# Macaron FFN–attention–FFN kernel in raw Bass: ordering of PSUM bank reuse in the TensorE tail after the head loop

A Trainium2 kernel in raw Bass, reviewed for correctness before it was run.

## The reference

~~~python
import numpy as np
import jax
import jax.numpy as jnp
def _softmax(x, axis=-1):
    return jax.nn.softmax(x, axis=axis)
def _gelu(x):
    return jax.nn.gelu(x, approximate=True)
def _silu(x):
    return jax.nn.silu(x)
def _sigmoid(x):
    return jax.nn.sigmoid(x)
def _layernorm(x, axis=-1, eps=1e-05):
    m = jnp.mean(x, axis=axis, keepdims=True)
    v = jnp.var(x, axis=axis, keepdims=True)
    return (x - m) / jnp.sqrt(v + eps)
def _scatter_add(tgt, idx, src, axis=0):
    return tgt.at[idx].add(src)
def _segment_sum(src, seg, n):
    return jax.ops.segment_sum(src, seg, n)
kernel_name = 'mk_macaron_d1_jaxref_r8_6b26a0'
def setup_inputs(seed: int=0):
    np.random.seed(seed)
    _w = jnp.asarray
    def _L0_attn_setup():
        import jax, jax.numpy as jnp
        import numpy as np
        HEADS = 8
        BLOCK = 32
        key = jax.random.key(seed)
        ks = jax.random.split(key, 4)
        b, n, d, f = (4, 512, 128, 128)
        x = jax.random.normal(ks[0], (b, n, d), dtype=jnp.float32)
        w_qkv = jax.random.normal(ks[1], (3 * d, d), dtype=jnp.float32) * d ** (-0.5)
        w_out = jax.random.normal(ks[2], (d, d), dtype=jnp.float32) * d ** (-0.5)
        b_out = jnp.zeros((d,), dtype=jnp.float32)
        proj = jax.random.normal(ks[3], (HEADS, d // HEADS, f), dtype=jnp.float32) * (d // HEADS) ** (-0.5)
        return {'x': x, 'w_qkv': w_qkv, 'w_out': w_out, 'b_out': b_out, 'proj': proj}
    _L0_attn_in = _L0_attn_setup()
    def _L0_ffn_setup():
        import jax, jax.numpy as jnp
        import numpy as np
        HIDDEN = 128
        INTER = 512
        key = jax.random.key(seed)
        k1, k2, k3, k4, k5 = jax.random.split(key, 5)
        hidden_states = jax.random.normal(k1, (4, 256, HIDDEN), dtype=jnp.float32)
        W1 = jax.random.normal(k2, (HIDDEN, INTER), dtype=jnp.float32) * (1.0 / np.sqrt(HIDDEN))
        b1 = jax.random.normal(k3, (INTER,), dtype=jnp.float32) * 0.02
        W2 = jax.random.normal(k4, (INTER, HIDDEN), dtype=jnp.float32) * (1.0 / np.sqrt(INTER))
        b2 = jax.random.normal(k5, (HIDDEN,), dtype=jnp.float32) * 0.02
        return {'hidden_states': hidden_states, 'W1': W1, 'b1': b1, 'W2': W2, 'b2': b2}
    _L0_ffn_in = _L0_ffn_setup()
    _d = {'L0_attn_x': _L0_attn_in['x'], 'L0_attn_w_qkv': _L0_attn_in['w_qkv'], 'L0_attn_w_out': _L0_attn_in['w_out'], 'L0_attn_b_out': _L0_attn_in['b_out'], 'L0_attn_proj': _L0_attn_in['proj'], 'L0_ffn_W1': _L0_ffn_in['W1'], 'L0_ffn_b1': _L0_ffn_in['b1'], 'L0_ffn_W2': _L0_ffn_in['W2'], 'L0_ffn_b2': _L0_ffn_in['b2']}
    _x0 = _d['L0_attn_x']
    _d['L0_attn_x'] = jax.random.normal(jax.random.fold_in(jax.random.key(seed), 1), (4, 512, 128), dtype=_x0.dtype)
    del _x0
    return _d
def reference(L0_attn_x, L0_attn_w_qkv, L0_attn_w_out, L0_attn_b_out, L0_attn_proj, L0_ffn_W1, L0_ffn_b1, L0_ffn_W2, L0_ffn_b2):
    def _L0_attn_ref(x, w_qkv, w_out, b_out, proj):
        import jax, jax.numpy as jnp
        import numpy as np
        HEADS = 8
        BLOCK = 32
        b, n, d = x.shape
        h = HEADS
        hd = d // h
        nb = n // BLOCK
        qkv = x @ w_qkv.T
        q, k, v = jnp.split(qkv, 3, axis=-1)
        def to_blocks(t):
            return t.reshape(b, n, h, hd).transpose(0, 2, 1, 3).reshape(b, h, nb, BLOCK, hd)
        q, k, v = (to_blocks(q), to_blocks(k), to_blocks(v))
        qp = jax.nn.elu(jnp.einsum('bhcsd,hdf->bhcsf', q, proj)) + 1.0
        kp = jax.nn.elu(jnp.einsum('bhcsd,hdf->bhcsf', k, proj)) + 1.0
        kv = jnp.einsum('bhcsf,bhcsd->bhcfd', kp, v)
        num = jnp.einsum('bhcsf,bhcfd->bhcsd', qp, kv)
        ksum = kp.sum(axis=3)
        z = 1.0 / (jnp.einsum('bhcsf,bhcf->bhcs', qp, ksum) + 1e-08)
        out = num * z[..., None]
        out = out.reshape(b, h, n, hd).transpose(0, 2, 1, 3).reshape(b, n, d)
        return out @ w_out.T + b_out
    def _L0_ffn_ref(hidden_states, W1, b1, W2, b2):
        import jax, jax.numpy as jnp
        import numpy as np
        HIDDEN = 128
        INTER = 512
        h = jax.nn.relu(jnp.einsum('bsh,hi->bsi', hidden_states, W1) + b1)
        return jnp.einsum('bsi,ih->bsh', h, W2) + b2
    x = L0_attn_x
    x = x + 0.5 * _L0_ffn_ref(_layernorm(x, axis=-1), L0_ffn_W1, L0_ffn_b1, L0_ffn_W2, L0_ffn_b2)
    x = x + _L0_attn_ref(_layernorm(x, axis=-1), L0_attn_w_qkv, L0_attn_w_out, L0_attn_b_out, L0_attn_proj)
    x = x + 0.5 * _L0_ffn_ref(_layernorm(x, axis=-1), L0_ffn_W1, L0_ffn_b1, L0_ffn_W2, L0_ffn_b2)
    return x
_drawn_inputs = setup_inputs
def setup_inputs(seed=0):
    import zlib
    import numpy as np
    out = dict(_drawn_inputs(seed))
    spreads = {'L0_attn_b_out': (0.0, 0.1)}
    factors = {'L0_attn_proj': 4.806, 'L0_ffn_b1': 5.173, 'L0_ffn_b2': 3.11}
    for name, (base, spread) in spreads.items():
        noise = np.random.default_rng([zlib.crc32(name.encode()), seed]).standard_normal(out[name].shape)
        drawn = base * np.exp(spread * noise) if base else spread * noise
        out[name] = jnp.asarray(drawn.astype(out[name].dtype))
    for name, factor in factors.items():
        out[name] = (out[name] * factor).astype(out[name].dtype)
    return out
~~~

## The kernel before

This version failed with a data race:

~~~text
PsumBankConflict: PSUM bank conflict (core 0): Activation READ(G0) and the earlier PE WRITE(G0) both use PSUM bank 5, partitions 0-31, and nothing orders them: the earlier instruction is PE instruction #983 and engine Activation is only synchronized with PE instructions through #971. Two engines may not access one 2048-byte PSUM bank within the same 32-partition quadrant at the same time, reads included and whether or not their bytes overlap (here partitions 0-127 on PE and 0-127 on Activation): the bank is one single-ported RAM per partition and the hardware does not arbitrate. On trn2 the NEFF runs to completion and NRT reports TRAINIUM_NC_ERROR_TYPE_PSUM_COLLISION (NRT_EXEC_COMPLETED_WITH_ERR, code 1004), a colliding read can return corrupted data and a colliding Activation or DVE write is mostly dropped; measured for every pairing of a PE write, an Activation read or write and a DVE read or write in one block, clean across quadrants and across banks. Order the two with a semaphore wait, or put them on different banks. (neuron-cc's scheduler fences such pairs, in a pass concourse does not run; Tile serializes the accesses to each PSUM bank.)
Prior Instruction I-1334 :  PE Matmult out=[dt.float32@G0_set+128:[[512, 128], [1, 128]]] in=[dt.float32@w2_set:[[512, 128], [1, 128]], dt.float32@hidden1_set+128:[[2048, 128], [1, 128]]] start_tensor_calc=False stop_tensor_calc=False tile_size=(128, 128) tile_position=(0, 0) 
[cut]
~~~

~~~python
from contextlib import ExitStack
import concourse.bass as bass
from concourse import mybir
F32 = mybir.dt.float32
F32R = mybir.dt.float32r
ALU = mybir.AluOpType
ACT = mybir.ActivationFunctionType
P = 128
D = 128
INTER = 512
NI = INTER // P
HEADS = 8
HD = D // HEADS
F = 128
BLOCK = 32
NB = P // BLOCK
VW = HD + 1
HALF = HEADS // 2
TERMS = 4
HI_HI, LO_HI, HI_LO, ONE = range(TERMS)
KROWS = TERMS * HD
FEAT_BUFS = 3
EPS = 1e-5
Z_EPS = 1e-8
TILES = (4, 4, 4, 4)
NC = len(TILES)
FIRST = tuple(sum(TILES[:c]) for c in range(NC))
NT = max(TILES)
ALL = sum(TILES)
CHUNK = NT * P
def macaron_kernel(nc, x, w_qkv, w_out, b_out, proj, W1, b1, W2, b2, out):
    x_tiles = x.rearrange("b n d -> (b n) d").rearrange("(t p) d -> p t d", p=P)
    out_tiles = out.rearrange("b n d -> (b n) d").rearrange("(t p) d -> p t d", p=P)
    with ExitStack() as ctx:
        def sb(name, shape, dt=F32):
            return ctx.enter_context(nc.sbuf_tensor(name, shape, dt))
        def sem(name):
            return ctx.enter_context(nc.semaphore(name))
        w1 = sb("w1", [P, INTER])
        w1_hi = sb("w1_hi", [P, INTER], F32R)
        w1_lo = sb("w1_lo", [P, INTER], F32R)
        w2 = sb("w2", [P, NI, D])
        wqkv_rows = sb("wqkv_rows", [P, 3, D])
        wqk = sb("wqk", [P, 2, D])
        wv_out = sb("wv_out", [P, 2, D])
        wout_rows = sb("wout_rows", [P, D])
        proj_rows = sb("proj_rows", [P, HEADS, F])
        proj_round = sb("proj_round", [P, HEADS, F], F32R)
        proj_packed = sb("proj_packed", [P, HEADS, F], F32R)
        minus_hi_lo = sb("minus_hi_lo", [P, 1])
        own_block = sb("own_block", [P, NB])
        b1_rows = sb("b1_rows", [NI, P])
        b1_cols = sb("b1_cols", [P, NI])
        b2_bc = sb("b2_bc", [P, D])
        b2_half = sb("b2_half", [P, D])
        bout_bc = sb("bout_bc", [P, D])
        ident = sb("ident", [P, P])
        minus_half = sb("minus_half", [P, NT])
        minus_one = sb("minus_one", [P, 1])
        sixteenth = sb("sixteenth", [P // TERMS, CHUNK])
        x_in = sb("x_in", [P, ALL, D])
        x_b2 = sb("x_b2", [P, ALL, D])
        x1_bout = sb("x1_bout", [P, ALL, D])
        x2_b2 = sb("x2_b2", [P, ALL, D])
        x1 = sb("x1", [P, NT, D])
        x2 = sb("x2", [P, NT, D])
        x3 = sb("x3", [P, 2, NT, D])
        stats = [sb(f"stats{k}", [P, NT, 6]) for k in range(3)]
        gap = [sb(f"gap{k}", [P, NT]) for k in range(3)]
        gap_sq = [sb(f"gap_sq{k}", [P, NT]) for k in range(3)]
        both = [sb(f"both{k}", [P, NT, 2]) for k in range(3)]
        spread = [sb(f"spread{k}", [P, NT]) for k in range(3)]
        mean = [sb(f"mean{k}", [P, NT]) for k in range(3)]
        var_eps = [sb(f"var_eps{k}", [P, NT]) for k in range(3)]
        rstd = [sb(f"rstd{k}", [P, NT]) for k in range(3)]
        xn = [sb(f"xn{k}", [P, NT, D]) for k in range(3)]
        xnT_hi = {0: sb("xnT_hi0", [P, CHUNK], F32R), 2: sb("xnT_hi2", [P, CHUNK], F32R)}
        xnT_lo = {0: sb("xnT_lo0", [P, CHUNK], F32R), 2: sb("xnT_lo2", [P, CHUNK], F32R)}
        xnT1 = sb("xnT1", [P, CHUNK])
        hidden = [sb(f"hidden{f}", [P, NI, CHUNK]) for f in range(2)]
        qk_hi = sb("qk_hi", [P, 2, CHUNK], F32R)
        qk_lo = sb("qk_lo", [P, 2, CHUNK], F32R)
        qk_packed = sb("qk_packed", [P, 2, HEADS, CHUNK], F32R)
        expo = sb("expo", [P, 2, 2, CHUNK])
        feat = sb("feat", [P, FEAT_BUFS, 2, CHUNK])
        scores_sb = sb("scores_sb", [P, 2, NT, BLOCK])
        v_rows = sb("v_rows", [P, NT, HEADS, VW])
        v_blocks = sb("v_blocks", [P, 2, NT, HEADS, NB, VW])
        z = sb("z", [P, 2, HALF, NB])
        z_inv = sb("z_inv", [P, 2, HALF, NB])
        attn = sb("attn", [P, NB, HEADS, HD])
        attnT = sb("attnT", [P, NT, NB, BLOCK])
        wide = [ctx.enter_context(nc.psum_tensor(f"wide{i}", [P, 2, 512], F32)) for i in range(2)]
        SO = ctx.enter_context(nc.psum_tensor("SO", [P, 512], F32))[:, :]
        GA, GB, GC = [ctx.enter_context(nc.psum_tensor(f"G{i}", [P, 512], F32))[:, :] for i in range(3)]
        S = SO[:, 0:NT * BLOCK]
        O = SO[:, P:P + HALF * NB * VW]
        W0A, W0B, W1A, W1B = wide[0][:, 0, :], wide[0][:, 1, :], wide[1][:, 0, :], wide[1][:, 1, :]
        w_loaded = [sem(f"w_loaded{i}") for i in range(8)]
        x_loaded = [sem(f"x_loaded{c}") for c in range(NC)]
        ones_moved = sem("ones_moved")
        qk_moved = [sem(f"qk_moved{g}") for g in range(2)]
        stored = sem("stored")
        pool_set = sem("pool_set")
        rows_set = sem("rows_set")
        ident_set = sem("ident_set")
        masks_set = sem("masks_set")
        w1_hi_ready = sem("w1_hi_ready")
        w1_lo_ready = sem("w1_lo_ready")
        w_turned = sem("w_turned")
        b1_turned = sem("b1_turned")
        b1_ready = sem("b1_ready")
        wqk_ready = sem("wqk_ready")
        wv_ready = sem("wv_ready")
        minus_one_set = sem("minus_one_set")
        proj_rounded = sem("proj_rounded")
        proj_ready = sem("proj_ready")
        turned = [sem(f"turned{k}") for k in range(3)]
        hidden_sum = [sem(f"hidden_sum{f}") for f in range(2)]
        hidden_ready = [sem(f"hidden_ready{f}") for f in range(2)]
        y_sum = [sem(f"y_sum{f}") for f in range(2)]
        qk_sum = sem("qk_sum")
        v_sum = sem("v_sum")
        v_ready = sem("v_ready")
        v_spread = sem("v_spread")
        feat_sum = sem("feat_sum")
        exp_done = sem("exp_done")
        feat_ready = sem("feat_ready")
        scored = sem("scored")
        scores_out = sem("scores_out")
        mixed = sem("mixed")
        z_part = sem("z_part")
        attn_ready = sem("attn_ready")
        attn_turned = sem("attn_turned")
        attnT_ready = sem("attnT_ready")
        out_sum = sem("out_sum")
        stat_part = [sem(f"stat_part{k}") for k in range(3)]
        rstd_ready = [sem(f"rstd_ready{k}") for k in range(3)]
        xn_ready = [sem(f"xn_ready{k}") for k in range(3)]
        xn_hi = [sem(f"xn_hi{k}") for k in range(3)]
        xn_lo = {0: sem("xn_lo0"), 2: sem("xn_lo2")}
        x1_ready = sem("x1_ready")
        x2_ready = sem("x2_ready")
        x3_ready = sem("x3_ready")
        qk_hi_ready = sem("qk_hi_ready")
        qk_lo_ready = sem("qk_lo_ready")
        b2_half_ready = sem("b2_half_ready")
        x_b2_ready = sem("x_b2_ready")
        x1_bout_ready = sem("x1_bout_ready")
        x2_b2_ready = sem("x2_b2_ready")
        W_W1, W_QKV, W_B1, W_W2, W_PROJ, W_OUT, W_BOUT, W_B2 = range(8)
        def wait(eng, semaphore, count):
            if count > 0:
                eng.wait_ge(semaphore, count)
        def rows(c):
            return slice(FIRST[c], FIRST[c] + TILES[c])
        def tokens(c):
            return slice(0, TILES[c] * P)
        block = ctx.enter_context(nc.Block())
        @block.sync
        def _(sp):
            def move_qk(c):
                def spread_rows(source, g, term):
                    sp.dma_start(qk_packed[term::TERMS, c % 2, g * HALF:(g + 1) * HALF, tokens(c)].bitcast(F32),
                                 source[:, g, tokens(c)].bitcast(F32)).then_inc(qk_moved[g], 16)
                wait(sp, feat_sum, HEADS * (c - 1))
                for g in range(2):
                    wait(sp, qk_hi_ready, 2 * c + g + 1)
                    spread_rows(qk_hi, g, HI_HI)
                    spread_rows(qk_hi, g, HI_LO)
                    wait(sp, qk_lo_ready, 2 * c + g + 1)
                    spread_rows(qk_lo, g, LO_HI)
            def store(c):
                wait(sp, x3_ready, c + 1)
                sp.dma_start(out_tiles[:, rows(c), :], x3[:, c % 2, 0:TILES[c], :]).then_inc(stored, 16)
            def load_x(c):
                sp.dma_start(x_in[:, rows(c), :], x_tiles[:, rows(c), :]).then_inc(x_loaded[c], 16)
            def load_proj(half):
                for term in (HI_HI, LO_HI, HI_LO):
                    first = half * KROWS + term
                    sp.dma_start(proj_rows[first:(half + 1) * KROWS:TERMS, :, :],
                                 proj.rearrange("h d f -> d h f")).then_inc(w_loaded[W_PROJ], 16)
            def move_ones(slot):
                sp.dma_start(qk_packed[ONE::TERMS, slot, :, :].bitcast(F32),
                             sixteenth[:, :].rearrange("p (a n) -> p a n", a=1).broadcast_to([P // TERMS, HEADS, CHUNK])
                             ).then_inc(ones_moved, 16)
            load_x(0)
            sp.dma_start(w1[:, :], W1).then_inc(w_loaded[W_W1], 16)
            sp.dma_start(wqkv_rows[:, :, :], w_qkv.rearrange("(s r) d -> r s d", s=3)).then_inc(w_loaded[W_QKV], 16)
            sp.dma_start(w2[:, :, :], W2.rearrange("(i p) d -> p i d", p=P)).then_inc(w_loaded[W_W2], 16)
            load_x(1)
            sp.dma_start(b2_bc[:, :], b2.rearrange("(a d) -> a d", a=1).broadcast_to([P, D])).then_inc(w_loaded[W_B2], 16)
            sp.dma_start(wout_rows[:, :], w_out).then_inc(w_loaded[W_OUT], 16)
            sp.wait_ge(rows_set, 1)
            load_proj(0)
            load_proj(1)
            sp.wait_ge(pool_set, 3)
            move_ones(0)
            for c in range(2, NC):
                load_x(c)
            sp.dma_start(bout_bc[:, :], b_out.rearrange("(a d) -> a d", a=1).broadcast_to([P, D])).then_inc(w_loaded[W_BOUT], 16)
            move_qk(0)
            move_ones(1)
            for c in range(NC):
                if c >= 2:
                    store(c - 2)
                if c + 1 < NC:
                    move_qk(c + 1)
            store(NC - 2)
            store(NC - 1)
            sp.wait_ge(stored, 16 * NC)
        @block.tensor
        def _(pe):
            def turn_normed(k, c, bank):
                for t in range(TILES[c]):
                    wait(pe, xn_ready[k], FIRST[c] + t + 1)
                    mm = pe.transpose(bank[:, t * P:(t + 1) * P], xn[k][:, t, :], ident[:, :])
                mm.then_inc(turned[k], 1)
            def ffn_up(f, c, i, bank):
                k, cols, bank = 2 * f, slice(i * P, (i + 1) * P), bank[:, tokens(c)]
                if i == 0:
                    wait(pe, xn_lo[k], c + 1)
                pe.matmul(bank, w1_hi[:, cols], xnT_hi[k][:, tokens(c)], start=True, stop=False)
                pe.matmul(bank, w1_lo[:, cols], xnT_hi[k][:, tokens(c)], start=False, stop=False)
                pe.matmul(bank, w1_hi[:, cols], xnT_lo[k][:, tokens(c)], start=False, stop=True).then_inc(hidden_sum[f], 1)
            def ffn_down(f, c, i, bank):
                wait(pe, hidden_ready[f], NI * c + i + 1)
                for t in range(TILES[c]):
                    mm = pe.matmul(bank[:, t * D:(t + 1) * D], hidden[f][:, i, t * P:(t + 1) * P], w2[:, i, :],
                                   start=(i == 0 and t == 0), stop=(i == NI - 1 and t == TILES[c] - 1))
                if i == NI - 1:
                    mm.then_inc(y_sum[f], 1)
            def qk_product(c, g, bank):
                wait(pe, xn_hi[1], c + 1)
                pe.matmul(bank[:, tokens(c)], wqk[:, g, :], xnT1[:, tokens(c)], start=True, stop=True).then_inc(qk_sum, 1)
            def v_product(c, bank):
                for t in range(TILES[c]):
                    mm = pe.matmul(bank[:, t * D:(t + 1) * D], xnT1[:, t * P:(t + 1) * P], wv_out[:, 0, :],
                                   start=True, stop=True)
                mm.then_inc(v_sum, 1)
            def feature_product(n):
                c, h = divmod(n, HEADS)
                if h % HALF == 0:
                    wait(pe, qk_moved[h // HALF], 3 * 16 * (c + 1))
                for s in range(2):
                    krows = slice(s * KROWS, (s + 1) * KROWS)
                    mm = pe.matmul(wide[n % 2][:, s, tokens(c)], proj_packed[krows, h, :],
                                   qk_packed[krows, c % 2, h, tokens(c)], start=True, stop=True)
                mm.then_inc(feat_sum, 1)
            def score(n):
                c = n // HEADS
                wait(pe, feat_ready, n + 1)
                for t in range(TILES[c]):
                    for j in range(NB):
                        tok = slice(t * P + j * BLOCK, t * P + (j + 1) * BLOCK)
                        mm = pe.matmul(S[j * BLOCK:(j + 1) * BLOCK, t * BLOCK:(t + 1) * BLOCK],
                                       feat[:, n % FEAT_BUFS, 1, tok], feat[:, n % FEAT_BUFS, 0, tok],
                                       start=True, stop=True)
                mm.then_inc(scored, 1)
            def mix(n):
                c, h = divmod(n, HEADS)
                wait(pe, scores_out, n + 1)
                if h == 0:
                    wait(pe, v_spread, c + 1)
                if h % HALF == 0:
                    wait(pe, attn_ready, n // HALF)
                col = (h % HALF) * NB * VW
                for t in range(TILES[c]):
                    mm = pe.matmul(O[t * BLOCK:(t + 1) * BLOCK, col:col + NB * VW], scores_sb[:, n % 2, t, :],
                                   v_blocks[:, c % 2, t, h, :, :].rearrange("p j w -> p (j w)"),
                                   start=True, stop=True)
                mm.then_inc(mixed, 1)
            def turn_attn(c, bank):
                q = TILES[c] * BLOCK
                wait(pe, attn_ready, 2 * c + 2)
                for j in range(NB):
                    mm = pe.transpose(bank[:, j * q:(j + 1) * q],
                                      attn[0:q, j, :, :].rearrange("p h d -> p (h d)"), ident[0:q, 0:q])
                mm.then_inc(attn_turned, 1)
            def out_product(c, bank):
                wait(pe, attnT_ready, c + 1)
                for t in range(TILES[c]):
                    mm = pe.matmul(bank[:, t * D:(t + 1) * D],
                                   attnT[:, t, :, :].rearrange("p j q -> p (j q)"), wv_out[:, 1, :],
                                   start=True, stop=True)
                mm.then_inc(out_sum, 1)
            def fill(c, s):
                new, mid, old, older = c + 2 < NC, c + 1 < NC, c >= 1, c >= 2
                if s == 0:
                    if older:
                        wait(pe, hidden_ready[1], NI * (c - 2) + 2)
                        ffn_down(1, c - 2, 0, GA)
                        ffn_down(1, c - 2, 1, GA)
                    if new:
                        if older:
                            wait(pe, hidden_ready[1], NI * (c - 1))
                        else:
                            wait(pe, x1_ready, c + 2)
                        turn_normed(0, c + 2, GB)
                elif s == 1:
                    if older:
                        ffn_down(1, c - 2, 2, GA)
                        ffn_down(1, c - 2, 3, GA)
                    if old:
                        if older:
                            wait(pe, hidden_ready[1], NI * (c - 2) + 3)
                        else:
                            wait(pe, hidden_ready[0], NI * (c + 2))
                        turn_attn(c - 1, GC)
                elif s == 2:
                    if mid:
                        if new:
                            wait(pe, xn_lo[0], c + 3)
                        else:
                            wait(pe, hidden_ready[1], NI * (c - 1))
                        turn_normed(1, c + 1, GB)
                    if old:
                        out_product(c - 1, GC)
                    if new:
                        if older:
                            wait(pe, x3_ready, c - 1)
                        elif old:
                            wait(pe, v_ready, c + 1)
                        else:
                            wait(pe, hidden_ready[0], NI * 2)
                        ffn_up(0, c + 2, 0, GA)
                elif s == 3:
                    if mid:
                        qk_product(c + 1, 0, GB)
                        wait(pe, hidden_ready[0], NI * 2)
                        wait(pe, x2_ready, c)
                        qk_product(c + 1, 1, GC)
                    if new:
                        wait(pe, hidden_ready[0], NI * (c + 2) + 1)
                        ffn_up(0, c + 2, 1, GA)
                elif s == 4:
                    if mid:
                        if new:
                            wait(pe, hidden_ready[0], NI * (c + 2) + 2)
                        else:
                            wait(pe, x3_ready, c - 1)
                        v_product(c + 1, GA)
                    if new:
                        wait(pe, qk_lo_ready, 2 * (c + 1) + 1)
                        ffn_up(0, c + 2, 2, GB)
                        wait(pe, qk_lo_ready, 2 * (c + 1) + 2)
                        ffn_up(0, c + 2, 3, GC)
                elif s == 5:
                    if old:
                        if mid:
                            wait(pe, v_ready, c + 2)
                        else:
                            wait(pe, x3_ready, c - 1)
                        turn_normed(2, c - 1, GA)
                    if new:
                        wait(pe, hidden_ready[0], NI * (c + 2) + 3)
                        ffn_down(0, c + 2, 0, GB)
                        ffn_down(0, c + 2, 1, GB)
                elif s == 6:
                    if new:
                        ffn_down(0, c + 2, 2, GB)
                        ffn_down(0, c + 2, 3, GB)
                    if old:
                        if new:
                            wait(pe, hidden_ready[0], NI * (c + 3))
                        elif mid:
                            wait(pe, qk_lo_ready, 2 * (c + 1) + 2)
                        ffn_up(1, c - 1, 0, GC)
                elif s == 7:
                    if old:
                        ffn_up(1, c - 1, 1, GA)
                        wait(pe, hidden_ready[1], NI * (c - 1) + 1)
                        ffn_up(1, c - 1, 2, GC)
                        if new:
                            wait(pe, x1_ready, c + 3)
                        elif mid:
                            wait(pe, qk_lo_ready, 2 * (c + 1) + 1)
                        else:
                            wait(pe, hidden_ready[1], NI * (c - 1))
                        ffn_up(1, c - 1, 3, GB)
            pe.wait_ge(ident_set, 1)
            pe.wait_ge(w_loaded[W_B1], 16)
            pe.transpose(SO[:, 0:NI], b1_rows[:, :], ident[0:NI, 0:NI]).then_inc(b1_turned, 1)
            turn_normed(0, 0, GA)
            pe.wait_ge(w_loaded[W_QKV], 16)
            for s in range(3):
                pe.transpose(W1A[:, s * D:(s + 1) * D], wqkv_rows[:, s, :], ident[:, :])
            pe.wait_ge(w_loaded[W_OUT], 16)
            pe.transpose(W1A[:, 3 * D:4 * D], wout_rows[:, :], ident[:, :]).then_inc(w_turned, 1)
            pe.wait_ge(w1_lo_ready, 1)
            for i, bank in enumerate((W0A, W0B, GB, GC)):
                ffn_up(0, 0, i, bank)
            pe.wait_ge(w_loaded[W_W2], 16)
            for i in range(NI):
                ffn_down(0, 0, i, W1B)
            pe.wait_ge(b1_ready, 1)
            turn_normed(0, 1, SO)
            ffn_up(0, 1, 0, W0A)
            ffn_up(0, 1, 1, W0B)
            ffn_up(0, 1, 2, GC)
            ffn_up(0, 1, 3, GA)
            turn_normed(1, 0, GB)
            pe.wait_ge(wqk_ready, 2)
            pe.wait_ge(wv_ready, 1)
            qk_product(0, 0, W1A)
            pe.wait_ge(x1_ready, 1)
            qk_product(0, 1, W1B)
            v_product(0, SO)
            for i in range(NI):
                ffn_down(0, 1, i, GB)
            pe.wait_ge(proj_ready, 1)
            pe.wait_ge(ones_moved, 16)
            feature_product(0)
            pe.wait_ge(qk_lo_ready, 2)
            feature_product(1)
            pe.wait_ge(v_ready, 1)
            for n in range(HEADS * NC):
                c, h = divmod(n, HEADS)
                if n:
                    mix(n - 1)
                score(n)
                if n + 2 < HEADS * NC:
                    if n + 2 == HEADS:
                        pe.wait_ge(ones_moved, 32)
                    feature_product(n + 2)
                fill(c, h)
            mix(HEADS * NC - 1)
            for i in range(NI):
                ffn_down(1, NC - 2, i, GA)
            turn_attn(NC - 1, GC)
            out_product(NC - 1, SO)
            turn_normed(2, NC - 1, GB)
            for i, bank in enumerate((W0A, W0B, W1A, W1B)):
                ffn_up(1, NC - 1, i, bank)
            for i in range(NI):
                ffn_down(1, NC - 1, i, GC)
        @block.scalar
        def _(act):
            def normed_hi(k, c, bank):
                wait(act, turned[k], c + 1)
                nc.scalar.copy(xnT_hi[k][:, tokens(c)], bank[:, tokens(c)]).then_inc(xn_hi[k], 1)
            def normed_copy(c, bank):
                wait(act, turned[1], c + 1)
                nc.scalar.copy(xnT1[:, tokens(c)], bank[:, tokens(c)]).then_inc(xn_hi[1], 1)
            def relu(f, c, i, bank):
                wait(act, hidden_sum[f], NI * c + i + 1)
                nc.scalar.activation(hidden[f][:, i, tokens(c)], bank[:, tokens(c)], ACT.Relu,
                                     bias=b1_cols[:, i:i + 1]).then_inc(hidden_ready[f], 1)
            def qk_hi_copy(c, g, bank):
                wait(act, qk_sum, 2 * c + g + 1)
                wait(act, qk_moved[g], 3 * 16 * c)
                nc.scalar.copy(qk_hi[:, g, tokens(c)], bank[:, tokens(c)]).then_inc(qk_hi_ready, 1)
            def v_copy(c, bank):
                wait(act, v_sum, c + 1)
                wait(act, v_spread, c)
                nc.scalar.copy(v_rows[:, 0:TILES[c], :, 0:HD].rearrange("p t h d -> p (t h) d"),
                               bank[:, tokens(c)].rearrange("p (th d) -> p th d", d=HD)).then_inc(v_ready, 1)
            def exp(n):
                c = n // HEADS
                wait(act, feat_sum, n + 1)
                nc.scalar.activation(expo[:, n % 2, :, tokens(c)], wide[n % 2][:, :, tokens(c)], ACT.Exp,
                                     bias=minus_one[:, 0:1]).then_inc(exp_done, 1)
            def scores_copy(n):
                c = n // HEADS
                wait(act, scored, n + 1)
                nc.scalar.copy(scores_sb[:, n % 2, 0:TILES[c], :].rearrange("p t q -> p (t q)"),
                               S[:, 0:TILES[c] * BLOCK]).then_inc(scores_out, 1)
            def attn_copy(c, bank):
                wait(act, attn_turned, c + 1)
                wait(act, out_sum, c)
                nc.scalar.copy(attnT[:, 0:TILES[c], :, :].rearrange("p t j q -> p j t q"),
                               bank[:, tokens(c)].rearrange("p (j t q) -> p j t q", j=NB, q=BLOCK)).then_inc(attnT_ready, 1)
            def fill(c, s):
                new, mid, old = c + 2 < NC, c + 1 < NC, c >= 1
                if s == 0 and new:
                    normed_hi(0, c + 2, GB)
                if s == 1 and old:
                    attn_copy(c - 1, GC)
                if s == 2 and mid:
                    normed_copy(c + 1, GB)
                if s == 2 and new:
                    relu(0, c + 2, 0, GA)
                if s == 3 and mid:
                    qk_hi_copy(c + 1, 0, GB)
                    qk_hi_copy(c + 1, 1, GC)
                if s == 3 and new:
                    relu(0, c + 2, 1, GA)
                if s == 4 and mid:
                    v_copy(c + 1, GA)
                if s == 4 and new:
                    relu(0, c + 2, 2, GB)
                    relu(0, c + 2, 3, GC)
                if s == 5 and old:
                    normed_hi(2, c - 1, GA)
                if s == 6 and old:
                    relu(1, c - 1, 0, GC)
                if s == 7 and old:
                    relu(1, c - 1, 1, GA)
                    relu(1, c - 1, 2, GC)
                    relu(1, c - 1, 3, GB)
            act.dma_start(b1_rows[:, :], b1.rearrange("(i p) -> i p", p=P)).then_inc(w_loaded[W_B1], 16)
            act.wait_ge(pool_set, 1)
            nc.scalar.mul(minus_one[:, :], minus_half[:, 0:1], 2.0).then_inc(minus_one_set, 1)
            act.wait_ge(w_loaded[W_W1], 16)
            nc.scalar.copy(w1_hi[:, :], w1[:, :]).then_inc(w1_hi_ready, 1)
            act.wait_ge(b1_turned, 1)
            nc.scalar.copy(b1_cols[:, :], SO[:, 0:NI]).then_inc(b1_ready, 1)
            normed_hi(0, 0, GA)
            act.wait_ge(b1_ready, 1)
            for i, bank in enumerate((W0A, W0B, GB, GC)):
                relu(0, 0, i, bank)
            act.wait_ge(wqk_ready, 2)
            nc.scalar.copy(wv_out[:, :, :].rearrange("p s d -> p (s d)"), W1A[:, 2 * D:4 * D]).then_inc(wv_ready, 1)
            normed_hi(0, 1, SO)
            act.wait_ge(w_loaded[W_PROJ], 16 * 6)
            nc.scalar.copy(proj_round[:, :, :], proj_rows[:, :, :]).then_inc(proj_rounded, 1)
            for i, bank in enumerate((W0A, W0B, GC, GA)):
                relu(0, 1, i, bank)
            normed_copy(0, GB)
            qk_hi_copy(0, 0, W1A)
            qk_hi_copy(0, 1, W1B)
            act.wait_ge(rows_set, 2)
            v_copy(0, SO)
            act.wait_ge(minus_one_set, 1)
            exp(0)
            exp(1)
            for n in range(HEADS * NC):
                c, h = divmod(n, HEADS)
                scores_copy(n)
                if n + 2 < HEADS * NC:
                    exp(n + 2)
                fill(c, h)
            attn_copy(NC - 1, GC)
            normed_hi(2, NC - 1, GB)
            for i, bank in enumerate((W0A, W0B, W1A, W1B)):
                relu(1, NC - 1, i, bank)
        @block.vector
        def _(dve):
            def norm_stats(k, c, src):
                n, base = TILES[c], 4 * c
                for t in range(n):
                    bn = nc.vector.bn_stats(stats[k][:, t, :], src[:, t, :])
                bn.then_inc(stat_part[k], 1)
                even, odd = stats[k][:, 0:n, 0:3], stats[k][:, 0:n, 3:6]
                wait(dve, stat_part[k], base + 1)
                nc.vector.tensor_tensor(gap[k][:, 0:n], even[:, :, 1], odd[:, :, 1], ALU.subtract)
                nc.vector.tensor_tensor(both[k][:, 0:n, :], even[:, :, 1:3], odd[:, :, 1:3], ALU.add).then_inc(stat_part[k], 1)
                wait(dve, stat_part[k], base + 2)
                nc.vector.tensor_tensor(gap_sq[k][:, 0:n], gap[k][:, 0:n], gap[k][:, 0:n], ALU.mult)
                nc.vector.tensor_scalar(mean[k][:, 0:n], both[k][:, 0:n, 0], 0.5, None, ALU.mult)
                nc.vector.tensor_scalar(spread[k][:, 0:n], both[k][:, 0:n, 1], 1.0 / D, EPS, ALU.mult, ALU.add).then_inc(stat_part[k], 1)
                wait(dve, stat_part[k], base + 3)
                nc.vector.scalar_tensor_tensor(out=var_eps[k][:, 0:n], in0=gap_sq[k][:, 0:n], scalar=0.25,
                                               in1=spread[k][:, 0:n], op0=ALU.mult, op1=ALU.add).then_inc(stat_part[k], 1)
            def norm_apply(k, c, src):
                wait(dve, rstd_ready[k], c + 1)
                wait(dve, turned[k], c)
                for t in range(TILES[c]):
                    nc.vector.tensor_scalar(xn[k][:, t, :], src[:, t, :], mean[k][:, t:t + 1],
                                            rstd[k][:, t:t + 1], ALU.subtract, ALU.mult).then_inc(xn_ready[k], 1)
            def normed_lo(k, c, bank):
                wait(dve, xn_hi[k], c + 1)
                nc.vector.tensor_tensor(xnT_lo[k][:, tokens(c)], bank[:, tokens(c)], xnT_hi[k][:, tokens(c)].bitcast(F32),
                                        ALU.subtract).then_inc(xn_lo[k], 1)
            def qk_lo_part(c, g, bank):
                wait(dve, qk_hi_ready, 2 * c + g + 1)
                wait(dve, qk_moved[g], 3 * 16 * c)
                nc.vector.tensor_tensor(qk_lo[:, g, tokens(c)], bank[:, tokens(c)], qk_hi[:, g, tokens(c)].bitcast(F32),
                                        ALU.subtract).then_inc(qk_lo_ready, 1)
            def feature(n):
                c = n // HEADS
                wait(dve, exp_done, n + 1)
                wait(dve, scored, n + 1 - FEAT_BUFS)
                nc.vector.scalar_tensor_tensor(
                    out=feat[:, n % FEAT_BUFS, :, tokens(c)], in0=expo[:, n % 2, :, tokens(c)], scalar=1.0,
                    in1=wide[n % 2][:, :, tokens(c)], op0=ALU.min, op1=ALU.max).then_inc(feat_ready, 1)
            def divide(c, half):
                n, q = HALF, TILES[c] * BLOCK
                sums = O[0:q, :].rearrange("p (h j w) -> p h j w", h=n, j=NB)
                wait(dve, mixed, HEADS * c + HALF * (half + 1))
                if HEADS * c + HALF * (half + 1) < HEADS * NC:
                    wait(dve, scores_out, HEADS * c + HALF * (half + 1) + 1)
                nc.vector.tensor_scalar(z[0:q, half, :, :], sums[:, :, :, HD], Z_EPS, None, ALU.add).then_inc(z_part, 1)
                wait(dve, z_part, 4 * c + 2 * half + 1)
                nc.vector.reciprocal(z_inv[0:q, half, :, :], z[0:q, half, :, :]).then_inc(z_part, 1)
                wait(dve, z_part, 4 * c + 2 * half + 2)
                wait(dve, attn_turned, c)
                nc.vector.tensor_tensor(
                    attn[0:q, :, n * half:n * (half + 1), :].rearrange("p j h d -> p h j d"),
                    sums[:, :, :, 0:HD],
                    z_inv[0:q, half, :, :].rearrange("p h (j a) -> p h j a", a=1).broadcast_to([q, n, NB, HD]),
                    ALU.mult).then_inc(attn_ready, 1)
            def add_half(dst, src, bank, c, ready):
                nc.vector.scalar_tensor_tensor(out=dst[:, 0:TILES[c], :],
                                               in0=bank[:, tokens(c)].rearrange("p (t d) -> p t d", d=D),
                                               scalar=0.5, in1=src[:, rows(c), :], op0=ALU.mult,
                                               op1=ALU.add).then_inc(ready, 1)
            def ffn_a_residual(c, bank):
                wait(dve, y_sum[0], c + 1)
                wait(dve, x_b2_ready, c + 1)
                wait(dve, x1_bout_ready, c)
                add_half(x1, x_b2, bank, c, x1_ready)
                wait(dve, x1_ready, c + 1)
                norm_stats(1, c, x1)
            def attn_residual(c, bank):
                wait(dve, out_sum, c + 1)
                wait(dve, x1_bout_ready, c + 1)
                wait(dve, x2_b2_ready, c)
                nc.vector.tensor_tensor(x2[:, 0:TILES[c], :], x1_bout[:, rows(c), :],
                                        bank[:, tokens(c)].rearrange("p (t d) -> p t d", d=D),
                                        ALU.add).then_inc(x2_ready, 1)
                wait(dve, x2_ready, c + 1)
                norm_stats(2, c, x2)
            def ffn_b_residual(c, bank):
                wait(dve, y_sum[1], c + 1)
                wait(dve, x2_b2_ready, c + 1)
                wait(dve, stored, 16 * (c - 1))
                add_half(x3[:, c % 2, :, :], x2_b2, bank, c, x3_ready)
            def fill(c, s):
                new, mid, old, older = c + 2 < NC, c + 1 < NC, c >= 1, c >= 2
                if s == 0 and mid:
                    norm_apply(1, c + 1, x1)
                if s == 0 and new:
                    normed_lo(0, c + 2, GB)
                if s == 1 and older:
                    ffn_b_residual(c - 2, GA)
                if s == 2 and old:
                    attn_residual(c - 1, GC)
                if s == 3 and mid:
                    qk_lo_part(c + 1, 0, GB)
                    qk_lo_part(c + 1, 1, GC)
                if s == 4 and old:
                    norm_apply(2, c - 1, x2)
                if s == 5 and old:
                    normed_lo(2, c - 1, GA)
                if s == 5 and c + 3 < NC:
                    wait(dve, x_loaded[c + 3], 16)
                    norm_stats(0, c + 3, x_in[:, rows(c + 3), :])
                if s == 6 and new:
                    ffn_a_residual(c + 2, GB)
                if s == 7 and c + 3 < NC:
                    norm_apply(0, c + 3, x_in[:, rows(c + 3), :])
            nc.vector.memset(proj_rows[:, :, :], 1.0).then_inc(rows_set, 1)
            nc.vector.memset(v_rows[:, :, :, HD:VW], 1.0).then_inc(rows_set, 1)
            dve.wait_ge(ident_set, 1)
            nc.vector.tensor_reduce(minus_hi_lo[:, :], ident.rearrange("p (r t) -> p t r", t=TERMS)[:, HI_LO, :],
                                    mybir.AxisListType.X, ALU.add, negate=True).then_inc(masks_set, 1)
            nc.vector.tensor_reduce(own_block[:, :], ident.rearrange("p (j q) -> p j q", j=NB),
                                    mybir.AxisListType.X, ALU.add).then_inc(masks_set, 1)
            dve.wait_ge(x_loaded[0], 16)
            norm_stats(0, 0, x_in[:, rows(0), :])
            norm_apply(0, 0, x_in[:, rows(0), :])
            dve.wait_ge(w1_hi_ready, 1)
            nc.vector.tensor_tensor(w1_lo[:, :], w1[:, :], w1_hi[:, :].bitcast(F32), ALU.subtract).then_inc(w1_lo_ready, 1)
            normed_lo(0, 0, GA)
            dve.wait_ge(x_loaded[1], 16)
            norm_stats(0, 1, x_in[:, rows(1), :])
            dve.wait_ge(w_turned, 1)
            turned_w = W1A.rearrange("p (s c) -> p s c", c=D)
            for s in range(2):
                nc.vector.tensor_copy(wqk[:, :, s * HALF * HD:(s + 1) * HALF * HD].rearrange("p g (d h) -> p g d h", h=HALF),
                                      turned_w[:, s, :].rearrange("p (g h d) -> p g d h", g=2, h=HALF)).then_inc(wqk_ready, 1)
            norm_apply(0, 1, x_in[:, rows(1), :])
            ffn_a_residual(0, W1B)
            normed_lo(0, 1, SO)
            norm_apply(1, 0, x1)
            dve.wait_ge(x_loaded[2], 16)
            norm_stats(0, 2, x_in[:, rows(2), :])
            dve.wait_ge(proj_rounded, 1)
            dve.wait_ge(masks_set, 1)
            nc.vector.scalar_tensor_tensor(out=proj_packed[:, :, :], in0=proj_round[:, :, :].bitcast(F32),
                                           scalar=minus_hi_lo[:, 0:1], in1=proj_rows[:, :, :], op0=ALU.mult,
                                           op1=ALU.add).then_inc(proj_ready, 1)
            for g, bank in enumerate((W1A, W1B)):
                qk_lo_part(0, g, bank)
            norm_apply(0, 2, x_in[:, rows(2), :])
            ffn_a_residual(1, GB)
            feature(0)
            feature(1)
            for n in range(HEADS * NC):
                c, h = divmod(n, HEADS)
                if h == 0 and c:
                    divide(c - 1, 1)
                if h == HALF:
                    divide(c, 0)
                if n + 2 < HEADS * NC:
                    feature(n + 2)
                fill(c, h)
            divide(NC - 1, 1)
            ffn_b_residual(NC - 2, GA)
            attn_residual(NC - 1, SO)
            norm_apply(2, NC - 1, x2)
            normed_lo(2, NC - 1, GB)
            ffn_b_residual(NC - 1, GC)
        @block.gpsimd
        def _(pool):
            def reciprocal_root(k, c):
                n = TILES[c]
                wait(pool, stat_part[k], 4 * (c + 1))
                nc.gpsimd.tensor_tensor(rstd[k][:, 0:n], var_eps[k][:, 0:n], minus_half[:, 0:n], ALU.pow).then_inc(rstd_ready[k], 1)
            def add_bias(dst, src, bias, c, ready):
                nc.gpsimd.tensor_tensor(dst[:, rows(c), :], src,
                                        bias[:, :].rearrange("p (a d) -> p a d", a=1).broadcast_to([P, TILES[c], D]),
                                        ALU.add).then_inc(ready, 1)
            def add_b2_to_x(c):
                pool.wait_ge(x_loaded[c], 16)
                add_bias(x_b2, x_in[:, rows(c), :], b2_half, c, x_b2_ready)
            def add_bout(c):
                wait(pool, x1_ready, c + 1)
                add_bias(x1_bout, x1[:, 0:TILES[c], :], bout_bc, c, x1_bout_ready)
            def add_b2(c):
                wait(pool, x2_ready, c + 1)
                add_bias(x2_b2, x2[:, 0:TILES[c], :], b2_half, c, x2_b2_ready)
            def spread_v(c):
                n = TILES[c] * HEADS
                wait(pool, v_ready, c + 1)
                wait(pool, mixed, HEADS * (c - 1))
                nc.gpsimd.tensor_tensor(
                    v_blocks[:, c % 2, 0:TILES[c], :, :, :].rearrange("p t h j d -> p (t h) j d"),
                    v_rows[:, 0:TILES[c], :, :].rearrange("p t h (a d) -> p (t h) a d", a=1).broadcast_to([P, n, NB, VW]),
                    own_block[:, :].rearrange("p (a j b) -> p a j b", a=1, b=1).broadcast_to([P, n, NB, VW]),
                    ALU.mult).then_inc(v_spread, 1)
            nc.gpsimd.memset(minus_half[:, :], -0.5).then_inc(pool_set, 1)
            nc.gpsimd.memset(ident[:, :], 0.0).then_inc(pool_set, 1)
            pool.wait_ge(pool_set, 2)
            nc.gpsimd.affine_select(out=ident[:, :], in_=ident[:, :], compare_op=ALU.not_equal, fill=1.0,
                                    base=0, pattern=[[-1, P]], channel_multiplier=1).then_inc(ident_set, 1)
            pool.wait_ge(ident_set, 1)
            nc.gpsimd.memset(sixteenth[:, :], 1.0 / HD).then_inc(pool_set, 1)
            reciprocal_root(0, 0)
            pool.wait_ge(w_loaded[W_B2], 16)
            nc.gpsimd.tensor_scalar(b2_half[:, :], b2_bc[:, :], 0.5, None, ALU.mult).then_inc(b2_half_ready, 1)
            reciprocal_root(0, 1)
            pool.wait_ge(b2_half_ready, 1)
            add_b2_to_x(0)
            reciprocal_root(1, 0)
            reciprocal_root(0, 2)
            add_b2_to_x(1)
            pool.wait_ge(w_loaded[W_BOUT], 16)
            add_bout(0)
            pool.wait_ge(masks_set, 2)
            spread_v(0)
            reciprocal_root(1, 1)
            add_bout(1)
            add_b2_to_x(2)
            for c in range(NC):
                if c >= 1:
                    reciprocal_root(2, c - 1)
                    add_b2(c - 1)
                if c + 1 < NC:
                    spread_v(c + 1)
                if c + 3 < NC:
                    reciprocal_root(0, c + 3)
                    add_b2_to_x(c + 3)
                if c + 2 < NC:
                    reciprocal_root(1, c + 2)
                    add_bout(c + 2)
            reciprocal_root(2, NC - 1)
            add_b2(NC - 1)
_INS = ['L0_attn_x', 'L0_attn_w_qkv', 'L0_attn_w_out', 'L0_attn_b_out', 'L0_attn_proj',
        'L0_ffn_W1', 'L0_ffn_b1', 'L0_ffn_W2', 'L0_ffn_b2']
def kernel(**inputs):
    import numpy as _np
    import concourse.bacc as _bacc
    from concourse import mybir as _mybir
    from concourse.bass_utils import run_bass_kernel_spmd as _run
    nc = _bacc.Bacc("TRN2", target_bir_lowering=False, num_devices=1)
    arrays, args = {}, []
    for name in _INS:
        a = _np.ascontiguousarray(inputs[name])
        arrays[f"in_{name}_dram"] = a
        args.append(nc.dram_tensor(f"in_{name}_dram", a.shape, _mybir.dt.from_np(a.dtype), kind="ExternalInput").ap())
    shape = inputs['L0_attn_x'].shape
    args.append(nc.dram_tensor("out_0_dram", shape, _mybir.dt.from_np(_np.dtype("float32")), kind="ExternalOutput").ap())
    macaron_kernel(nc, *args)
    r = _run(nc, [arrays], core_ids=[0])
    return r.results[0]["out_0_dram"]
~~~

## The change

The kernel runs a half-step FFN, block-local linear attention and a second half-step FFN over four chunks of 512 tokens. Five engine streams are synchronised by hand and share eight PSUM banks. After the head loop, TensorE must still finish the second FFN's down projection for chunk 2 in bank `GA`, which just held one of that FFN's up-projection outputs. The change makes TensorE wait until ScalarE's ReLU has drained that output before the down projection starts in the bank, as the in-loop version already does.

~~~diff
--- before.py
+++ after.py
@@ -424,8 +424,9 @@
                         pe.wait_ge(ones_moved, 32)
                     feature_product(n + 2)
                 fill(c, h)
             mix(HEADS * NC - 1)
+            pe.wait_ge(hidden_ready[1], NI * (NC - 2) + 2)
             for i in range(NI):
                 ffn_down(1, NC - 2, i, GA)
             turn_attn(NC - 1, GC)
             out_product(NC - 1, SO)
~~~

## The check

The check is the build for the chip, then a run in the instruction-level simulator with its race detector on. The run must end, and the outputs must be finite and agree with the reference within bounds. The ways it can end:

A. it passes
B. a data race: two accesses to the same memory (SBUF, PSUM or DRAM) that nothing orders, a PSUM bank conflict among them
C. a semaphore race: a wait that different increments can meet, or an increment or clear that is not ordered with a wait and can change what the wait sees
D. deadlock or hang: instructions wait on each other for ever, whether the build finds the cycle, the simulator stops, or the run times out
E. NaN or inf turns up in an output or on the way
F. wrong values: finite, but they differ from the reference by more than the check allows
G. a read of memory that was never written or still holds another tile's data, or an access out of bounds
H. the build refuses the kernel: no space, an operand or instruction that the hardware rules do not allow, or a check of the builder such as low-precision accumulation
I. the chip stops the program with an error

## The review, before the run

**The reported conflict.** With NC = 4, `fill(3, 7)` issues `ffn_up(1, 2, 1, GA)`, and ScalarE drains it with `relu(1, c - 1, 1, GA)`. That ReLU is increment 4·2+2 = 10 of `hidden_ready[1]`. The tail's `ffn_down(1, NC - 2, 0, GA)` by itself waits only for 9, which is the ReLU of i = 0 from GC.

The instruction numbers agree. If the `GA` up-projection ends at #971, then six matmuls for i = 2 and 3 and four for `mix(31)` put `ffn_down` t = 0 at #982 and t = 1 at #983.

The new `pe.wait_ge(hidden_ready[1], NI * (NC - 2) + 2)` waits for exactly 10. In-loop, `fill` s == 0 uses the same expression for chunk c-2.

**Can the new wait hang?** No. `relu(1,2,1)` needs `hidden_sum[1]` ≥ 10, already issued by TensorE. It also needs `scores_copy(31)` ahead of it on ScalarE, which depends on `score(31)`, issued earlier. Only ScalarE increments `hidden_ready[1]`, in order.

**Tail banks, which the earlier run had not finished checking.**
- GA: the last DVE reader before it is `normed_lo(2,2,GA)`, covered by `wait(pe, xn_lo[k], c + 1)` in `ffn_up(1,2,0)`. After the down projection only `ffn_b_residual(2, GA)` reads it, on `y_sum[1]` ≥ 3, and nobody writes it again.
- GC: `turn_attn(3, GC)` follows `ffn_down` i = 3, which waited for 12, so `relu(1,2,2,GC)` (11) is done. `ffn_down(1,3,·,GC)` follows `out_product`, which waited `attnT_ready` ≥ 4, so `attn_copy(3, GC)` is done.
- SO: `mix(31)` waited `scores_out` ≥ 32 and `turn_attn` waited `attn_ready` ≥ 8. Both the S copy and the O divide are therefore over before `out_product(3, SO)`.
- GB: `relu(1,2,3,GB)` is increment 12, already awaited before `turn_normed(2,3,GB)`. `normed_lo` waits `xn_hi`, so ScalarE and DVE do not read GB together.
- W0A to W1B: `score(31)` waited `feat_ready` ≥ 32, which follows every `exp` and `feature`.

**SBUF reuse in the tail.**
- `hidden[1]` is rewritten only after `hidden_sum[1]` ≥ 13, behind all of `ffn_down(1,2)`.
- `xn[2]` is guarded by `turned[2]` ≥ 3, `xnT_hi/lo[2]` by `turned[2]` and `xn_hi[2]`, `attnT` by `out_sum` ≥ 3 and `x2` by `x2_b2_ready` ≥ 3.
- `var_eps[2]` and `rstd[2]` are ordered through `rstd_ready[2]` and `stat_part[2]` (16).

**Tail dependency chain.** divide(3,1) → turn_attn → attn_copy → out_product → attn_residual → GpSimd root → norm_apply → turn → hi/lo → up → ReLU → down → x3 → store. No engine's program order inverts it. The final `stored` wait is 64, matching four stores of 16.

**Least trusted place: `stored`.** `wait(dve, stored, 16 * (c - 1))` waits for 16 at c = 2 and 32 at c = 3. Nothing on `stored` makes store(1) wait for store(0), or store(2) for store(1). The Trainium skill's DMA page says two in-flight DMAs sharing one semaphore can fill each other's count, so this is weak on silicon.

In time, store(0) starts about one chunk before store(1). `ones_moved` has the same static shape: two SP DMAs with no wait on `ones_moved` between them, and TensorE waiting for 16. The earlier run got past that point without complaint. That is evidence rather than proof.

**Accumulation.** `start=(i == 0 and t == 0)` clears the whole bank's bits once, later t slices overwrite, and i = 1..3 add. Nothing else writes GA between them.

**Layout and numerics.**
- Bank names match across TensorE, ScalarE and DVE at every `fill` step and in the prologue and tail.
- The q/k packing (s, d, h → 4·d+term), the sixteen 1/16 rows giving u+1, and max(min(exp(u),1), u+1) reproduce elu+1.
- The bn_stats merge gives the right variance.
- The three-term hi/lo products keep nearly fp32 accuracy, and exp stays finite at these input scales.

Chances: A 0.79, B 0.06, C 0.07, D 0.02, E 0.01, F 0.03, G 0.01, H 0.005, I 0.005

Forecast: A

## The result

The version failed with a semaphore race.

~~~text
SemaphoreRace: DVE (I-2167) waits for semaphore $115 stored >= 32, which can be met by SP (I-117) (incremented it to 32) and also by SP (I-119) (incremented it to 48): on hardware the wait may pass after either.
~~~

## The repair

A later version passed the same check. Against the failing version:

~~~diff
--- before.py
+++ after.py
@@ -100,7 +100,7 @@
         x_loaded = [sem(f"x_loaded{c}") for c in range(NC)]
         ones_moved = sem("ones_moved")
         qk_moved = [sem(f"qk_moved{g}") for g in range(2)]
-        stored = sem("stored")
+        stored = [sem(f"stored{i}") for i in range(2)]
         pool_set = sem("pool_set")
         rows_set = sem("rows_set")
         ident_set = sem("ident_set")
@@ -172,7 +172,7 @@
                     spread_rows(qk_lo, g, LO_HI)
             def store(c):
                 wait(sp, x3_ready, c + 1)
-                sp.dma_start(out_tiles[:, rows(c), :], x3[:, c % 2, 0:TILES[c], :]).then_inc(stored, 16)
+                sp.dma_start(out_tiles[:, rows(c), :], x3[:, c % 2, 0:TILES[c], :]).then_inc(stored[c % 2], 16)
             def load_x(c):
                 sp.dma_start(x_in[:, rows(c), :], x_tiles[:, rows(c), :]).then_inc(x_loaded[c], 16)
             def load_proj(half):
@@ -208,7 +208,8 @@
                     move_qk(c + 1)
             store(NC - 2)
             store(NC - 1)
-            sp.wait_ge(stored, 16 * NC)
+            for i in range(2):
+                sp.wait_ge(stored[i], 16 * ((NC + 1 - i) // 2))
         @block.tensor
         def _(pe):
             def turn_normed(k, c, bank):
@@ -615,7 +616,7 @@
             def ffn_b_residual(c, bank):
                 wait(dve, y_sum[1], c + 1)
                 wait(dve, x2_b2_ready, c + 1)
-                wait(dve, stored, 16 * (c - 1))
+                wait(dve, stored[c % 2], 16 * (c // 2))
                 add_half(x3[:, c % 2, :, :], x2_b2, bank, c, x3_ready)
             def fill(c, s):
                 new, mid, old, older = c + 2 < NC, c + 1 < NC, c >= 1, c >= 2
~~~

## Why

**The fault.** All four output stores raise one semaphore: `sp.dma_start(out_tiles[:, rows(c), :], x3[:, c % 2, 0:TILES[c], :]).then_inc(stored, 16)`. In SP order the increments reach 16, 32, 48 and 64 for store(0) to store(3). `x3` has two slots, so before VectorE rewrites a slot, `ffn_b_residual` runs `wait(dve, stored, 16 * (c - 1))`. The only VectorE wait for 32 is c = 3, the tail call `ffn_b_residual(NC - 1, GC)`. It is meant to say that store(1), the last reader of slot 1, has finished.

**Order of events.**
- `store(c)` waits only for `x3_ready` ≥ c + 1. SP waits for `stored` nowhere before its final line.
- store(1) is released by the `x3_ready` increment of `ffn_b_residual(1, GA)` in `fill(3, 1)`.
- store(2) is released by the increment of `ffn_b_residual(NC - 2, GA)`. On VectorE that call precedes the c = 3 wait, so store(1) and store(2) may both be in flight when the wait executes.
- store(3) needs `x3_ready` ≥ 4, which is raised after the wait, so it is not a candidate.

The two candidates are therefore the increments to 32 (store(1), I-117) and to 48 (store(2), I-119), as the message says. With store(0) landed, 15 engine completions from store(1) and one from store(2) already make 16 + 15 + 1 = 32, although store(1) is unfinished.

**The change under review did not cause this.** The `stored` lines are the same before and after it. VectorE waits for `y_sum[1]` ≥ 4 just before the reported wait, and the last `ffn_down(1, NC - 1, i, GC)` raises that. TensorE had therefore run its whole tail, the former conflict in GA included. The earlier run stopped before the c = 3 wait could pass.

**The repair.** There are now two semaphores, indexed by slot.
- store(1) and store(3) raise `stored[1]`. The c = 3 wait becomes `stored[1]` ≥ 16·(3 // 2) = 16. Only store(1) can meet it, because store(3) lies behind the very write that the wait guards.
- At c = 2 the wait is `stored[0]` ≥ 16. Only store(0) can meet it, because store(2) needs `x3_ready` ≥ 3.
- At c = 0 and 1 the count is 0, and `wait` emits nothing.
- The final loop waits for 16·(5 // 2) = 32 and 16·(4 // 2) = 32, which covers all four stores.

This cures the fault: two stores in flight no longer share a semaphore. The declaration, the increment and the VectorE wait are the cure. The rewritten final wait follows from the split. No line of the repair is unrelated.

**Not settled.** The c = 2 wait for 16 has the same look, yet the message names the later one. A reading that fits is that `move_qk(3)` follows store(0) on SP, and TensorE waits for its full completion through `qk_moved`. The Trainium skill's DMA page makes a semaphore increment land after every earlier write of its engine, and these shapes use all 16 engines, so store(0) would have landed by then. Nothing of that kind lies between store(1) and the c = 3 wait. Whether the checker reasons this way is not run.

## On a chip

By the skill's DMA page, two DMAs in flight on one semaphore can fill each other's count, so the wait could pass early and VectorE could overwrite `x3` slot 1 while store(1) still reads it, putting chunk 3's values into chunk 1's output. In the code, store(1) is released in `fill(3, 1)` and the wait stands at the very end of the tail, so a real loss looks unlikely. No chip run is shown.

## The review in hindsight

The review found the cause and chose another letter. It called `stored` the least trusted place, wrote that nothing makes "store(2) for store(1)" wait, and recalled the skill's warning about shared semaphores. It then gave C only 0.07.

The step that went wrong is "`ones_moved` has the same static shape", taken as evidence that the checker tolerates it. The shapes are not the same. `load_x(2)` follows `move_ones(0)` on SP. VectorE runs `dve.wait_ge(x_loaded[2], 16)` before it raises `proj_ready`, and TensorE waits for `proj_ready` before `ones_moved`. A later DMA of the same queue, which like `move_ones(0)` uses all 16 engines, is thus known complete by then. No such DMA stands between store(1) and the c = 3 wait.

The timing remark, "store(0) starts about one chunk before store(1)", concerns the pair at c = 2. The decisive pair is store(1) and store(2) against the wait for 32. VectorE had released store(0), store(1) and store(2) when it reached that wait; with store(0) landed, the code alone leaves two candidates, without any run.

The review's work on GA, the new wait and the tail banks was right: the run went past all of them.

## What to carry to other kernels

For every wait on a DMA semaphore, list the DMAs that can be released before the wait passes; if more than one can still be in flight on that semaphore, an intermediate count does not say which has landed. Give each buffer slot its own semaphore, as the skill's DMA page advises and the repair does. When a change moves a failure later, audit the waits behind the old stopping point, because the earlier run says nothing about them. Before a similar pattern that passed is taken as reassurance, check that the same orderings stand behind both.
